# A change to a kernel

A Trainium2 kernel in raw Bass. Each change is traced through the code before it is run; then its result is given, and at the end why.

## The inputs

From the reference program:

~~~python
kernel_name = 'mk_decoder_preln_d1_seqx_r4_d7d0c3'
~~~

The reference program's inputs, by name, type and shape:

~~~text
x: float32 [16, 256, 256]
ctx_1024: float32 [16, 256, 256]
L0_attn_Wq: float32 [256, 256]
L0_attn_Wk: float32 [256, 256]
L0_attn_Wv: float32 [256, 256]
L0_attn_Wo: float32 [256, 256]
L0_attn_omega: float32 [128, 64]
L0_attn_W1: float32 [256, 1024]
L0_attn_b1: float32 [1024]
L0_attn_W2: float32 [1024, 256]
L0_attn_b2: float32 [256]
L0_attn_gamma: float32 [256]
L0_attn_beta: float32 [256]
L0_xattn_edge_index: int32 [2, 16]
L0_xattn_Wq: float32 [256, 256]
L0_xattn_bq: float32 [256]
L0_xattn_Wk: float32 [256, 256]
L0_xattn_bk: float32 [256]
L0_xattn_Wv: float32 [256, 256]
L0_xattn_bv: float32 [256]
L0_ffn_Wg: float32 [16, 256]
L0_ffn_W1: float32 [16, 256, 176]
L0_ffn_W2: float32 [16, 176, 256]
L0_ffn_W3: float32 [16, 256, 176]
~~~

## The kernel

This version passes the check below. Parts that the changes do not touch are left out, as marked.

~~~python
from contextlib import ExitStack
import concourse.bass as bass
from concourse import mybir
F32 = mybir.dt.float32
F32R = mybir.dt.float32r
I32 = mybir.dt.int32
BF16 = mybir.dt.bfloat16
ALU = mybir.AluOpType
ACT = mybir.ActivationFunctionType
AX_X = mybir.AxisListType.X
P = 128
LN_EPS = 1e-5
ATTN_LN_EPS = 1e6
FEAT_EPS = 1e-6
def decoder(nc, x, ctxT, WqT, WkT, Wv, Wo, omegaT, W1, b1, W2, b2, gamma, beta,
            xWqT, xbq, xWkT, xbk, xWvT, xbv, WgT, E1, E3, E2, out):
    NSEQ, S, D = x.shape
    DC = D // P
    TS = S // P
    NT = NSEQ * TS
    DH, M = omegaT.shape
    H = D // DH
    FF = W1.shape[1]
    FC = FF // P
    NE = WgT.shape[1]
    INTER = E1.shape[2]
    IR = INTER - P
    LO = 64
    TOPK = 2
    SLOT_TILES = NT * TOPK + NE
# ... lines 31 to 37 left out
    assert SLOT_TILES <= P and SLOT_TILES % 16 == 0 and IR <= LO and LO + IR <= P
    RW = D + 16
    EXPERT_ROWS = NT * P
    ROW_TILES = NE * NT + 1
# ... lines 42 to 47 stand in the diff
    ADDING = 3
    SURE = SLOT_TILES - GB
    TILES = (NASSIGN + NE * (P - 1)) // P
    LEFT = TILES - SURE
# ... lines 52 to 54 left out
    with ExitStack() as stack:
        def sb(name, shape, dt=F32):
# ... lines 57 to 63 stand in the diff
        bet_sb = sb("bet_sb", [P, DC])
        bq_sb = sb("bq_sb", [P, DC])
# ... lines 66 to 72 left out
        before = sb("before", [P, P])
# ... lines 74 to 84 left out
        zero_rows = sb("zero_rows", [P, TS * RW])
# ... lines 86 to 106 left out
        need_i, need_s = sb("need_i", [P, NE], I32), sb("need_s", [P, NE], I32)
        total, need, cum_a, cum_b, ended, ended_need = (sb(n, [P, NE]) for n in (
            "total", "need", "cum_a", "cum_b", "ended", "ended_need"))
# ... lines 110 to 125 stand in the diff
        def pair(name, n):
# ... lines 127 to 132 stand in the diff
        qpT = sb1("qpT", [P, H, S])
# ... lines 134 to 200 stand in the diff
        fused_ps = sem("fused_ps")
        split_hi, split_lo, pool_split_lo, b1_ps, b1_ready = (sem(n) for n in (
# ... lines 203 to 221 left out
        wo_ps, y_ready = sem("wo_ps"), sem("y_ready")
        zT_ps, hT_ready = sem("zT_ps"), sem("hT_ready")
        w1_ps, relu_ready, fT_ready = sem("w1_ps"), sem("relu_ready"), sem("fT_ready")
        w2_ps, xb2_ready, x1_ready = sem("w2_ps"), sem("xb2_ready"), sem("x1_ready")
# ... lines 226 to 229 left out
        v2_ps, v2_ready, prT_ps, prT_ready = sem("v2_ps"), sem("v2_ready"), sem("prT_ps"), sem("prT_ready")
        av_ps, xbv_ready, x2_ready = sem("av_ps"), sem("xbv_ready"), sem("x2_ready")
        xn3T_ps, xn3T_ready = sem("xn3T_ps"), sem("xn3T_ready")
        logit_ps, logit_ready = sem("logit_ps"), sem("logit_ready")
# ... lines 234 to 256 stand in the diff
        def buffer_of(r):
            return max(0, r - (NSEQ - 3)) if isinstance(r, int) else 0
        def hold(eng, s, value):
            eng.wait_ge(s, value)
            eng.sem_inc(held)
# ... lines 262 to 268 stand in the diff
            turn(NSEQ + 1, None, None, NSEQ - 1, NSEQ - 2, None)
            turn(NSEQ + 2, None, None, None, NSEQ - 1, None)
        def in_groups(step, eng, begin=None):
            for u in range(GB):
# ... lines 273 to 280 left out
            for u in range(LEFT):
                step(SURE + u, u, True)
        def first(n):
# ... lines 284 to 289 stand in the diff
            def load(dst, src, s):
                sp.dma_start(dst, src).then_inc(s, 16)
            def load_x(n):
                if not first(n):
                    sp.wait_ge(x_loaded, n * 16)
                sp.dma_start(X[:, tiles_of(n), :], x_v[:, tiles_of(n), :]).then_inc(x_loaded, 16)
# ... lines 296 to 309 left out
            load(raw_xk[:, :, :], xWkT.rearrange("(c p) n -> p c n", p=P), cross_loaded)
            load(raw_xv[:, :, :], xWvT.rearrange("(c p) n -> p c n", p=P), cross_loaded)
            load(bq_sb[:, :], xbq, cross_loaded)
            load(bk_sb[:, :], xbk, cross_loaded)
# ... lines 314 to 341 stand in the diff
                    if not (isinstance(b, int) and b == NSEQ - 1):
                        sp.wait_ge(ctx_ready, b + 1)
                        sp.dma_start(ctx_raw, ctx_v[:, bass.ds(b + 1, 1), :, :]
                                     .rearrange("p b c s -> p (b c) s")).then_inc(ctx_loaded, 16)
# ... lines 346 to 353 stand in the diff
            sp.wait_ge(x2_stored, 16 * NSEQ)
            sp.wait_ge(zeroed, 16 * (NSEQ + 1))
            sp.wait_ge(plan_ready, 1)
            tiles = [tile_of(s) for s in range(3)]
            sp.wait_ge(placed, NSEQ * 16 * TOPK * TS)
# ... lines 359 to 390 left out
        def _(pool):
# ... lines 392 to 399 left out
            pool.affine_select(out=ident[:, :], in_=ones[:, :], compare_op=ALU.is_equal, fill=0.0, base=0,
                               pattern=[[-1, P]], channel_multiplier=1).then_inc(const_ready, 1)
            pool.affine_select(out=before[:, :], in_=ones[:, :], compare_op=ALU.is_gt, fill=0.0, base=0,
                               pattern=[[1, P]], channel_multiplier=-1).then_inc(const_ready, 1)
            for lo in (0, S):
                pool.affine_select(out=mask[:, lo:lo + P], in_=mask[:, lo:lo + P], compare_op=ALU.is_ge, fill=0.0,
                                   base=0, pattern=[[1, P]], channel_multiplier=-1).then_inc(const_ready, 1)
            fl = {"allow_small_or_imprecise_dtypes": True}
            pool.iota(back[:, :, :], pattern=[[0, TS], [-1, NE]], base=NE, channel_multiplier=0, **fl)\
                .then_inc(const_ready, 1)
            pool.iota(part_no[:, :], pattern=[[1, 1]], base=0, channel_multiplier=1, **fl).then_inc(const_ready, 1)
            for c in (place0[:, :], carry[:, 0, :]):
                pool.iota(c, pattern=[[NT * P, NE]], base=0, channel_multiplier=0, **fl).then_inc(const_ready, 1)
# ... lines 413 to 420 stand in the diff
            pool.wait_ge(const_ready, N_CONST)
            def root(n, seq, eps):
                pool.wait_ge(mv_ready[n], seq + 1)
                pool.tensor_tensor(veps[:, n, :], mv[:, n, :, 1], eps[:, :], ALU.add).then_inc(veps_ready[n], 1)
                pool.wait_ge(veps_ready[n], seq + 1)
                pool.tensor_tensor(rstd[:, n, :], veps[:, n, :], halfneg[:, :], ALU.pow).then_inc(rstd_ready[n], 1)
            def add_bias(seq, row, after, done):
                hold(pool, after, seq + 1)
                xs = X[:, tiles_of(seq), :]
                pool.tensor_tensor(xs, xs, row[:, :].unsqueeze(1).broadcast_to([P, TS, D]), ALU.add).then_inc(done, 1)
# ... lines 431 to 461 left out
            def keep_rows(r):
                kept = (rows, rows_cross, rows_last)[buffer_of(r)]
# ... lines 464 to 473 left out
            def store_rows(r):
                kept = (rows, rows_cross, rows_last)[buffer_of(r)]
# ... lines 476 to 483 left out
            def turn(i, a, f, b, r, nxt):
# ... lines 485 to 505 left out
                last_cross = isinstance(i, int) and i == NSEQ + 1
# ... lines 507 to 536 left out
            root(0, 0, eps_ln)
            pool.wait_ge(ffn_loaded, 16 * 6)
            pool.wait_ge(cross_loaded, 16 * 7)
# ... lines 540 to 546 stand in the diff
                    .then_inc(edges_loaded, 16)
            def scatter(s, u):
                hold(pool, sidx_ready, s + 1)
                hold(pool, yg_ready, s + 1)
                hold(pool, may_add, s + 1)
                pool.indirect_dma_start(out_rows, bass.IndirectOffsetOnAxis(sidx[:, u:u + 1], 0), yg[:, u, :], None,
                                        bounds_check=NT * P - 1, oob_is_err=False, compute_op=ALU.add).then_inc(scattered[u], 16)
            in_groups(lambda s, u, last: scatter(s, u), pool)
        @block.tensor
        def _(pe):
            def mm(out_, lhsT, rhs, start=True, stop=True):
                return pe.matmul(out_, lhsT, rhs, start=start, stop=stop)
            def keep_clock(bank, n):
                for _ in range(n):
                    mm(ps[:, bank, 0:S], ident[:, :], mask[:, 0:S])
            def turn_tiles(bank, src):
                for c in range(DC):
                    for t in range(TS):
                        lo = c * S + t * P
# ... lines 566 to 585 left out
            def fuse(n):
                for c in range(DC):
                    for h in range(H):
                        lo = n * H * D + h * D + c * P
# ... lines 590 to 597 left out
            def turn_cross_weights():
                pe.wait_ge(cross_loaded, 16 * 7)
                for bank, raw in ((6, raw_xq), (7, raw_xk)):
                    for e in range(DC):
                        for c in range(DC):
                            lo = e * D + c * P
# ... lines 604 to 635 left out
            def turn(i, a, f, b, r, nxt):
                last_ffn = isinstance(i, int) and i == NSEQ
                last_cross = isinstance(i, int) and i == NSEQ + 1
# ... lines 639 to 808 left out
                if a is not None:
                    pe.wait_ge(attnT_ready, a + 1)
                    by_token(3, attnT, wo).then_inc(wo_ps, 1)
# ... lines 812 to 814 left out
            pe.wait_ge(const_ready, N_CONST)
# ... lines 816 to 818 left out
            in_turns(pe, turn)
            keep_clock(2, 9)
# ... lines 821 to 827 stand in the diff
                e = expert_at.pop(u, None)
                if e is None:
                    e = nc.values_load_multi_w_load_instructions(
                        expert_i[0:1, bass.ds(s, 1)], engines=[mybir.EngineType.PE], min_val=0, max_val=NE - 1,
# ... lines 832 to 835 left out
            def turn_rows(s, u):
                pe.wait_ge(rows_loaded[u], (s - u) * PER + 16)
                for c in range(DC):
                    last = pe.transpose(ps[:, u % 2, c * P:(c + 1) * P], xg[:, u, c * P:(c + 1) * P], ident[:, :])
# ... lines 840 to 849 stand in the diff
                for c in range(2):
                    last = pe.transpose(ps[:, 4 + u % 2, c * P:(c + 1) * P], hid[:, u % 2, c * P:(c + 1) * P],
                                        ident[:, :])
                last.then_inc(hidT_ps, 1)
            def down(s, u):
# ... lines 855 to 858 left out
                def part(hid_part, c, w, rows, start, stop):
                    return mm(ps[:, 6 + u % 2, 0:D], hidT[hid_part][0:rows, u % 2, c, :],
                              w[0:rows, bass.ds(e, 1), :].rearrange("p e d -> p (e d)"), start, stop)
                part(0, 0, e2a[0], P, True, False)
                part(0, 0, e2a[1], P, False, False)
                part(0, 1, e2b, LO + IR, False, False)
# ... lines 865 to 871 stand in the diff
            def slot_tiles(s, u, last):
                if isinstance(s, int) and s == 1:
                    pe.wait_ge(edges_loaded, 16 * 2)
                    for o in range(2):
                        last_mm = mm(ps[0:1, 1, (2 + o) * P:(3 + o) * P], edge[:, o, D:D + 1], ident[:, :])
                    last_mm.then_inc(edge_ps, 1)
                if isinstance(s, int) and s == 3:
                    pe.wait_ge(edges_read, 1)
                if not (last and u + 2 >= LEFT):
                    turn_rows(s + 2, (u + 2) % GB)
# ... lines 882 to 888 stand in the diff
            in_groups(slot_tiles, pe, expert_at.clear)
            down(TILES - 1, LEFT - 1)
        @block.scalar
        def _(act):
            def copy(out_, in_):
# ... lines 894 to 905 stand in the diff
            def split_fused(n, w):
# ... lines 907 to 909 left out
            act.wait_ge(const_ready, N_CONST)
            act.wait_ge(attn_loaded, 16 * 2)
            for w, raw in ((wv, raw_v), (wo, raw_o)):
                copy(w[0], raw[:, :, :]).then_inc(split_hi, 1)
# ... lines 914 to 926 left out
            def turn(i, a, f, b, r, nxt):
                last_ffn = isinstance(i, int) and i == NSEQ
                last_cross = isinstance(i, int) and i == NSEQ + 1
# ... lines 930 to 966 left out
                if f is not None:
                    act.wait_ge(zT_ps, f + 1)
                    copy(hT[0], bank(4)).then_inc(hT_hi, 1)
                if a is not None:
                    features(0)
                if b is not None:
                    act.wait_ge(q_ps, b + 1)
                    for c in range(DC):
                        last = act.activation(qT[0][:, c, :], bank(6)[:, c, :], ACT.Identity, bias=bg_sb[:, c:c + 1])
# ... lines 976 to 984 stand in the diff
                    act.wait_ge(cross_loaded, 16 * 7)
                    copy(xwv[0], raw_xv[:, :, :]).then_inc(split_hi, 1)
# ... lines 987 to 1024 left out
                if b is not None:
                    act.wait_ge(prT_ps, b + 1)
                    copy(prT[0], bank(7)).then_inc(prT_hi, 1)
                if last_ffn or last_cross:
                    choice_counts(r)
                if a is not None:
                    for n in range(2):
                        act.wait_ge(qpT_ps, a * 2 + (n + 1))
# ... lines 1033 to 1038 stand in the diff
                    copy_router_rows(b, 7)
                if a is not None:
                    act.wait_ge(attnT_ps, a + 1)
                    copy(attnT[0], bank(2)).then_inc(attnT_hi, 1)
                if nxt is not None:
                    copy_next(nxt)
                if first(i):
                    for n, nat in enumerate((nat_q, nat_k)):
                        act.wait_ge(cross_w_ps, n + 1)
                        copy(nat, bank(6 + n)).then_inc(cross_w_ready, 1)
                    act.wait_ge(cross_w_ps, 3)
# ... lines 1050 to 1073 stand in the diff
                    .then_inc(rows_loaded[u], 16)
            def gate_half(s, u):
                if not (isinstance(s, int) and s < 2):
                    act.wait_ge(hid_ready, s - 1)
                act.wait_ge(e13_ps, s + 1)
                act.activation(silu[:, u % 2, :], ps[:, 2 + u % 2, 0:INTER], ACT.Silu).then_inc(silu_ready, 1)
# ... lines 1080 to 1085 left out
            def rows_out(s, u):
                if not (isinstance(s, int) and s < GB):
                    act.wait_ge(scattered[u], (s - u) * PER + 16)
# ... lines 1089 to 1103 stand in the diff
                act.wait_ge(scattered[u], 16 * (SLOT_TILES // GB + int(u < LEFT)))
        @block.vector
        def _(dve):
# ... lines 1107 to 1140 left out
            def rest_fused(n, w):
                for c in range(DC):
                    dve.wait_ge(split_hi, 2 + 2 * n + c + 1)
                    dve.scalar_tensor_tensor(w[1][:, c, :], ps[:, 2 * n + c, :], PROJ_SCALE,
                                             w[0][:, c, :].bitcast(F32), ALU.mult, ALU.subtract).then_inc(split_lo, 1)
# ... lines 1146 to 1150 left out
            for c in range(DC):
# ... lines 1152 to 1165 stand in the diff
                def then(ins):
# ... lines 1167 to 1180 left out
            def gates(r):
# ... lines 1182 to 1187 left out
                kept = (rows, rows_cross, rows_last)[buffer_of(r)]
# ... lines 1189 to 1220 left out
            def turn(i, a, f, b, r, nxt):
                last_ffn = isinstance(i, int) and i == NSEQ
                last_cross = isinstance(i, int) and i == NSEQ + 1
# ... lines 1224 to 1338 left out
                if nxt is not None:
                    dve.wait_ge(xn_kept, nxt)
                    ln_apply(0, nxt, lambda t: x_tile(nxt, t), xn_next, xn_ready)
                if last_ffn:
                    ln_apply(2, f, lambda t: x_tile(f, t), xn2, xn2_ready)
# ... lines 1344 to 1353 stand in the diff
                    dve.tensor_scalar(den[:, :, :], num[:, :, :, DH], FEAT_EPS, None, ALU.add).then_inc(den_ready, 1)
                    dve.wait_ge(den_ready, a + 1)
                    dve.reciprocal(rden[:, :, :], den[:, :, :]).then_inc(rden_ready, 1)
                    dve.wait_ge(rden_ready, a + 1)
# ... lines 1358 to 1363 stand in the diff
                if f is not None and not last_ffn:
# ... lines 1365 to 1367 left out
                if a is not None:
                    dve.wait_ge(wo_ps, a + 1)
                    dve.wait_ge(xn_kept, a + 1)
                    dve.tensor_tensor(y, bank(3), xn, ALU.add).then_inc(y_ready, 1)
# ... lines 1372 to 1391 left out
            while n < NE:
                dst = cbufs[0]
# ... lines 1394 to 1401 left out
            then(dve.tensor_tensor(row_f[:, :], part_no[:, :], first_tile[:, :], ALU.subtract))
            dve.scalar_tensor_tensor(row_g[:, :], expert_of_tile[:, :], float(NT), row_f[:, :], ALU.mult, ALU.add)\
                .then_inc(row_ready, 1)
# ... lines 1405 to 1411 stand in the diff
            dve.tensor_scalar(expert_i[:, :], ps[0:1, 1, 0:SLOT_TILES], float(NE - 1), None, ALU.min).then_inc(plan_ready, 1)
            dve.wait_ge(plan_ready, 1)
            for k in range(1, ADDING):
# ... lines 1415 to 1421 left out
            def edge_rows():
                dve.wait_ge(edge_ps, 1)
                dve.tensor_copy(edge_row[:, :, :], ps[0:1, 1, 2 * P:4 * P].rearrange("p (o t) -> p o t", o=2)[:, :, 0:SLOT_TILES])\
                    .then_inc(edges_read, 1)
                dve.wait_ge(edges_read, 1)
# ... lines 1427 to 1434 left out
            def numbers_of_tiles():
                for k in range(1, ADDING):
# ... lines 1437 to 1448 stand in the diff
                                  ALU.mult)
                dve.tensor_tensor(hid[:, u % 2, P + LO:LO + INTER], ps[:, 2 + u % 2, INTER + P:2 * INTER],
                                  silu[:, u % 2, P:INTER], ALU.mult).then_inc(hid_ready, 1)
            def hidden_in(s, u):
                dve.wait_ge(hidT_hi, s + 1)
                dve.tensor_tensor(hidT[1][:, u % 2], ps[:, 4 + u % 2, 0:2 * P].rearrange("p (c s) -> p c s", c=2),
                                  hidT[0][:, u % 2].bitcast(F32), ALU.subtract).then_inc(hidT_ready, 1)
# ... lines 1456 to 1516 left out
~~~

## The check

Each version is built for the chip and then run in the instruction-level simulator with its race detector on. The run must end, and the outputs must be finite and agree with the reference within bounds. A version can fail by a data race, a semaphore race, a deadlock, NaN or inf, wrong values, a read of memory that it has not written, or a refusal by the build. The simulator fills memory that was never written with NaN and refuses most reads of bytes that still belong to an earlier tile.

## Change 1, to the kernel above

~~~diff
--- before.py
+++ after.py
@@ -42,6 +42,15 @@
     row_dram = nc.dram_tensor("expert_rows", (ROW_TILES * P, RW), F32, kind="Internal").ap()
     row_tiles = row_dram.rearrange("(t p) w -> p t w", p=P)
     row_bands = row_dram[0:NE * EXPERT_ROWS, :].rearrange("(e k p q) w -> p k e (q w)", e=NE, k=NSEQ, p=P)
+    PARTS, FIRST_PART = 11, 4
+    PART = NE * D * INTER // (P * PARTS)
+    assert P * PARTS * PART == NE * D * INTER and FIRST_PART + PARTS == NSEQ - 1
+    def in_parts(w):
+        return w.rearrange("e a b -> (e a b)").rearrange("(p k n) -> p k n", p=P, k=PARTS)
+    expert_raw = (E1, E3, E2)
+    expert_hi, expert_lo = (tuple(nc.dram_tensor(f"{n}_{part}", w.shape, F32, kind="Internal").ap()
+                                  for n, w in (("expert_up", E1), ("expert_gate", E3), ("expert_down", E2)))
+                            for part in ("hi", "lo"))
     x_v = x.rearrange("b (t p) d -> p (b t) d", p=P)
     ctx_v = ctxT.rearrange("b (c p) s -> p b c s", p=P)
     GB = 8
@@ -57,7 +66,6 @@
             return stack.enter_context(nc.sbuf_tensor(name, shape, dt))
         def sem(name):
             return stack.enter_context(nc.semaphore(name))
-        X = sb("X", [P, NT, D])
         wg_sb = sb("wg_sb", [P, DC, NE])
         b1_sb = sb("b1_sb", [P, FC])
         gam_sb = sb("gam_sb", [P, DC])
@@ -110,16 +118,11 @@
         expert_of_tile, first_tile, row_f, row_g = (sb(n, [P, 1]) for n in (
             "expert_of_tile", "first_tile", "row_f", "row_g"))
         silu_first = sb("silu_first", [P, 1])
-        tile_i = sb("tile_i", [1, SLOT_TILES], I32)
-        expert_i = sb("expert_i", [1, SLOT_TILES], I32)
         round_of = sb("round_of", [1, SLOT_TILES])
-        other_expert = sb("other_expert", [1, ADDING - 1, SLOT_TILES])
-        real = sb("real", [1, SLOT_TILES])
         late_need = sb("late_need", [1, 2], I32)
         row_c = sb("row_c", [P, 1])
         edge_i = sb("edge_i", [P, 2], I32)
         first_round = sb("first_round", [16, GB, GB])
-        added_need = sb("added_need", [1, ADDING - 1, SLOT_TILES], I32)
         early_scope = ExitStack()
         def sb1(name, shape, dt=F32, scope=early_scope):
             return scope.enter_context(nc.sbuf_tensor(name, shape, dt))
@@ -127,6 +130,7 @@
             return tuple(sb1(f"{name}_{part}", [P, n], F32R)[:, :] for part in ("hi", "lo"))
         def cut(tiles, pattern, **sizes):
             return tuple(t.rearrange(pattern, **sizes) for t in tiles)
+        X = sb1("X", [P, NT, D])
         wq, wk = (cut(pair(n, DC * H * M), "p (c n) -> p c n", c=DC) for n in ("wq", "wk"))
         wv, wo = (cut(pair(n, DC * D), "p (c n) -> p c n", c=DC) for n in ("wv", "wo"))
         phi = sb1("phi", [P, 4, H, M])
@@ -134,67 +138,90 @@
         kpT = sb1("kpT", [P, H, S])
         xnT, attnT = (cut(pair(n, DC * S), "p (c s) -> p c s", c=DC) for n in ("xnT", "attnT"))
         attn_cols = 2 * (2 * DC * H * M + 2 * DC * D) + 4 * H * M + 2 * H * S + 4 * DC * S
-        assert DC * NE * 2 * INTER <= attn_cols
+        up_cols = NE * 2 * INTER
+        assert 2 * up_cols <= attn_cols
         w1 = cut(pair("w1", DC * FF), "p (c n) -> p c n", c=DC)
+        hT = cut(pair("hT", DC * S), "p (c s) -> p c s", c=DC)
         w2 = cut(pair("w2", FC * D), "p (c n) -> p c n", c=FC)
-        hT = cut(pair("hT", DC * S), "p (c s) -> p c s", c=DC)
-        freed_cols = attn_cols + 2 * (DC * FF + FC * D) + 2 * DC * S
+        hidden_cols = 2 * (DC * FF + DC * S)
+        freed_cols = attn_cols + hidden_cols + 2 * FC * D
+        assert 3 * up_cols <= attn_cols + hidden_cols
         with ExitStack() as raw_scope:
             raw_wT = sb1("raw_wT", [DH, 2 * H * D + M], F32, raw_scope)
             raw_v, raw_o = (sb1(f"raw_{n}", [P, DC, D], F32, raw_scope) for n in "vo")
             raw_w1 = sb1("raw_w1", [P, DC, FF], F32, raw_scope)
+            raw_xq = sb1("raw_xq", [P, DC, D], F32, raw_scope)
+        fT = cut(pair("fT", FC * S), "p (f s) -> p f s", f=FC)
+        part_raw = sb1("part_raw", [P, 3, PART])
+        part_hi2 = sb1("part_hi2", [P, PART], F32R)
+        xwv = cut(pair("xwv", DC * D), "p (c n) -> p c n", c=DC)
+        y = sb1("y", [P, TS, D])[:, :, :]
+        attn = y
+        freed_cols += 2 * FC * S + 4 * PART + 2 * DC * D + TS * D
+        with ExitStack() as raw_scope:
             raw_w2 = sb1("raw_w2", [P, FC, D], F32, raw_scope)
-            raw_xq, raw_xk, raw_xv = (sb1(f"raw_x{n}", [P, DC, D], F32, raw_scope) for n in "qkv")
-        fT = cut(pair("fT", FC * S), "p (f s) -> p f s", f=FC)
-        freed_cols += 2 * FC * S
+            raw_xk, raw_xv = (sb1(f"raw_x{n}", [P, DC, D], F32, raw_scope) for n in "kv")
         xn2T, qT, v2, prT, ctx = (cut(pair(n, DC * S), "p (c s) -> p c s", c=DC) for n in (
             "xn2T", "qT", "v2", "prT", "ctx"))
-        xwq, xwv = (cut(pair(n, DC * D), "p (c n) -> p c n", c=DC) for n in ("xwq", "xwv"))
-        xn_attn = sb1("xn_attn", [P, 3 * TS * D])
-        xn_next, xn, attn = (xn_attn[:, n * TS * D:(n + 1) * TS * D].rearrange("p (t d) -> p t d", t=TS) for n in range(3))
-        y, xn2, pr, xn3, xn3T, ctx_raw = (sb1(n, [P, TS, D])[:, :, :] for n in (
-            "y", "xn2", "pr", "xn3", "xn3T", "ctx_raw"))
+        xwq = cut(pair("xwq", DC * D), "p (c n) -> p c n", c=DC)
+        xn2, pr, ctx_raw = (sb1(n, [P, TS, D])[:, :, :] for n in ("xn2", "pr", "ctx_raw"))
         wrow = sb1("wrow", [P, D])
-        xrow_full = sb1("xrow_full", [P, TS, D])
+        xn3, xn3T = (sb1(n, [P, TS, D])[:, :, :] for n in ("xn3", "xn3T"))
+        xn_attn = sb1("xn_attn", [P, TS * TOPK * RW])
+        xn_next, xn = (xn_attn[:, n * TS * D:(n + 1) * TS * D].rearrange("p (t d) -> p t d", t=TS) for n in range(2))
+        xrow_full = pr
         nat_q, nat_k = xn3T, pr
         bk_rows = xn3.rearrange("p t d -> p (t d)")[:, 0:DC * P].rearrange("p (c s) -> p c s", c=DC)
         relu_v1 = sb1("relu_v1", [P, 4 * S + TS * H * V1W])
         relu = relu_v1[:, 0:4 * S].rearrange("p (a b s) -> p a b s", a=2, b=2)
         v1 = relu_v1[:, 4 * S:].rearrange("p (t h d) -> p t h d", t=TS, h=H)
         assert TS * TOPK * RW <= 4 * S + TS * H * V1W
-        rows_cross = xn_attn[:, 0:TS * TOPK * RW].rearrange("p (t j w) -> p t j w", t=TS, j=TOPK)
+        rows_cross = xn_attn[:, :].rearrange("p (t j w) -> p t j w", t=TS, j=TOPK)
         rows_last = relu_v1[:, 0:TS * TOPK * RW].rearrange("p (t j w) -> p t j w", t=TS, j=TOPK)
         aT = phi[:, :, :, :].rearrange("p g h m -> p (g h m)")[:, 0:H * ATW].rearrange("p (h s) -> p h s", h=H)
         early_scope.close()
-        QE = NE // 4
-        e13_sb = sb("e13_sb", [P, DC, NE, 2 * INTER])
-        assert attn_cols == DC * NE * 2 * INTER + QE * D
-        e2_tmp_a = sb("e2_tmp_a", [P, QE, D], F32R)
-        e2a = tuple(sb(f"e2a_{part}", [P, NE, D], F32R)[:, :, :] for part in ("hi", "lo"))
-        e2b = sb("e2b", [P, NE, D], F32R)[:, :, :]
-        e2_tmp = (e2_tmp_a, sb("e2_tmp_b", [P, QE, D], F32R))
-        assert freed_cols == attn_cols + 3 * NE * D + QE * D
-        narrow = sb("narrow", [P, 17 * 512])
+        assert up_cols <= (PARTS + 1) * TS * D and 3 * up_cols + 3 * NE * D <= freed_cols
+        def weights(kind, dt, scope):
+            def w(name, *shape):
+                return sb1(f"{name}_{kind}", [P, *shape], dt, scope)
+            lo0 = w("e13_lo0", NE, 2 * INTER)
+            w("last_rows", NT * D - up_cols)
+            lo1 = w("e13_lo1", NE, 2 * INTER)
+            hi = w("e13_hi", DC, NE, 2 * INTER)
+            a_hi, b, a_lo = (w(n, NE, D)[:, :, :] for n in ("e2a_hi", "e2b", "e2a_lo"))
+            return (hi[:, :, :, :], (lo0[:, :, :], lo1[:, :, :])), ((a_hi, a_lo), b)
+        with ExitStack() as landing_scope:
+            (e13_hi_in, e13_lo_in), (e2a_in, e2b_in) = weights("in", F32, landing_scope)
+        (e13_hi, e13_lo), (e2a, e2b) = weights("kept", F32R, stack)
+        sb("between", [P, freed_cols - 3 * up_cols - 3 * NE * D + 1])
+        narrow_cols = 512 + GB * (RW + D) + 2 * RW + (ADDING + 1) * SLOT_TILES + 2 * INTER
+        narrow = sb("narrow", [P, narrow_cols])
         place = [0]
         def carve(n):
             place[0] += n
             return narrow[:, place[0] - n:place[0]]
         PER = 16 // GB
+        hid = carve(2 * 2 * P).rearrange("p (u i) -> p u i", u=2)
         xg = carve(GB * RW).rearrange("p (u w) -> p u w", u=GB)
         edge = carve(2 * RW).rearrange("p (o w) -> p o w", o=2)
         edge_row = carve(2 * SLOT_TILES)[0:1].rearrange("p (o t) -> p o t", o=2)
         meeting = carve((ADDING - 1) * SLOT_TILES)[0:1].rearrange("p (k t) -> p k t", k=ADDING - 1)
         yg = carve(GB * D).rearrange("p (u d) -> p u d", u=GB)
-        xgT = carve(2 * D).rearrange("p (u c s) -> p u c s", u=2, c=DC)
         silu = carve(2 * INTER).rearrange("p (u i) -> p u i", u=2)
-        hid = carve(2 * 2 * P).rearrange("p (u i) -> p u i", u=2)
         hidT = tuple(sb(f"hidT_{part}", [P, 2, 2, P], F32R)[:, :, :, :] for part in ("hi", "lo"))
+        xgT = tuple(sb(f"xgT_{part}", [P, 2, DC, P], F32R)[:, :, :, :] for part in ("hi", "lo"))
         sidx = sb("sidx", [P, GB], I32)
+        tile_i, expert_i = (sb(n, [1, SLOT_TILES], I32) for n in ("tile_i", "expert_i"))
+        other_expert = sb("other_expert", [1, ADDING - 1, SLOT_TILES])
+        added_need = sb("added_need", [1, ADDING - 1, SLOT_TILES], I32)
+        real = sb("real", [1, SLOT_TILES])
         ps = stack.enter_context(nc.psum_tensor("ps", [P, 8, 512], F32))
         fuse_loaded, attn_loaded, ffn_loaded, cross_loaded = (sem(n) for n in (
             "fuse_loaded", "attn_loaded", "ffn_loaded", "cross_loaded"))
-        em_loaded, e2a_loaded, e2_loaded = sem("em_loaded"), sem("e2a_loaded"), sem("e2_loaded")
-        hid_zero, e2_hi, e2_ready = (sem(n) for n in ("hid_zero", "e2_hi", "e2_ready"))
+        em_loaded, e2_loaded = sem("em_loaded"), sem("e2_loaded")
+        part_loaded, part_hi_ready, part_lo_ready, parts_kept = (sem(n) for n in (
+            "part_loaded", "part_hi_ready", "part_lo_ready", "parts_kept"))
+        hid_zero = sem("hid_zero")
         x_loaded, ctx_loaded, rows_kept = sem("x_loaded"), sem("ctx_loaded"), sem("rows_kept")
         ids_kept = sem("ids_kept")
         blank, const_ready = sem("blank"), sem("const_ready")
@@ -234,23 +261,23 @@
         chosen, gated = sem("chosen"), sem("gated")
         ranked = sem("ranked")
         routed = sem("routed")
-        (zeros_ready, zeroed, oh_ready, rank_ps, counts_ready, hot_used, place_ready, placed,
+        (zeroed, oh_ready, rank_ps, counts_ready, hot_used, place_ready, placed,
          gap_ready, egap_ready, row_ready, expert_ps, plan_ready) = (sem(n) for n in (
-             "zeros_ready", "zeroed", "oh_ready", "rank_ps", "counts_ready", "hot_used",
+             "zeroed", "oh_ready", "rank_ps", "counts_ready", "hot_used",
              "place_ready", "placed", "gap_ready", "egap_ready", "row_ready", "expert_ps", "plan_ready"))
         sidx_ready = sem("sidx_ready")
-        edges_ready, edges_loaded, edge_ps, edges_read, ranges_ready = (sem(n) for n in (
-            "edges_ready", "edges_loaded", "edge_ps", "edges_read", "ranges_ready"))
+        edges_loaded, edge_ps, edges_read, ranges_ready = (sem(n) for n in (
+            "edges_loaded", "edge_ps", "edges_read", "ranges_ready"))
         rows_loaded = [sem(f"rows_loaded{u}") for u in range(GB)]
         scattered = [sem(f"scattered{u}") for u in range(GB)]
-        xgT_ps, xgT_ready, e13_ps, silu_ready, hid_ready = (sem(n) for n in (
-            "xgT_ps", "xgT_ready", "e13_ps", "silu_ready", "hid_ready"))
+        xgT_ps, xgT_hi, xgT_ready, e13_ps, silu_ready, hid_ready = (sem(n) for n in (
+            "xgT_ps", "xgT_hi_ready", "xgT_ready", "e13_ps", "silu_ready", "hid_ready"))
         hidT_ps, hidT_hi, hidT_ready, e2_ps, yg_ready = (sem(n) for n in (
             "hidT_ps", "hidT_hi_ready", "hidT_ready", "e2_ps", "yg_ready"))
         x2_stored, gates_ready, may_add = (sem(n) for n in (
             "x2_stored", "gates_ready", "may_add"))
         held = sem("held")
-        N_CONST = 18
+        N_CONST = 20
         N_ATTN_SPLIT = 6
         N_DVE_SPLIT = N_ATTN_SPLIT + 6
         N_POOL_SPLIT = 3
@@ -262,7 +289,8 @@
         def in_turns(eng, turn):
             for i in range(3):
                 turn(i, i, i - 1 if i >= 1 else None, i - 2 if i >= 2 else None, None, i + 1)
-            with eng.Fori(3, NSEQ - 1) as i:
+            turn(3, 3, 2, 1, 0, 4)
+            with eng.Fori(FIRST_PART, NSEQ - 1) as i:
                 turn(i, i, i - 1, i - 2, i - 3, i + 1)
             turn(NSEQ - 1, NSEQ - 1, NSEQ - 2, NSEQ - 3, NSEQ - 4, None)
             turn(NSEQ, None, NSEQ - 1, NSEQ - 2, NSEQ - 3, None)
@@ -284,6 +312,11 @@
             return isinstance(n, int) and n == 0
         def tiles_of(seq):
             return bass.ds(seq * TS, TS)
+        def splits_part(i):
+            return not isinstance(i, int)
+        def part_his(i):
+            olds = [X[:, tiles_of(i - n), :].rearrange("p t d -> p (t d)").bitcast(F32R) for n in (4, 3)]
+            return *olds, part_hi2[:, :]
         block = stack.enter_context(nc.Block())
         @block.sync
         def _(sp):
@@ -314,28 +347,55 @@
             load(bv_sb[:, :], xbv.partition_broadcast(P), cross_loaded)
             load(wg_sb[:, :, :], WgT.rearrange("(c p) n -> p c n", p=P), cross_loaded)
             load(ctx_raw, ctx_v[:, 0, :, :], ctx_loaded)
-            sp.wait_ge(zeros_ready, 1)
+            sp.wait_ge(const_ready, N_CONST)
             sp.dma_start(row_tiles[:, ROW_TILES - 1, :], zero_rows[:, 0:RW]).then_inc(zeroed, 16)
             def clear_band(k):
                 hold(sp, zeroed, (k + 1) * 16)
                 sp.dma_start(row_bands[:, bass.ds(k, 1), :, :].rearrange("p k e w -> p (k e) w"),
                              zero_rows[:, :].unsqueeze(1).broadcast_to([P, NE, TS * RW])).then_inc(zeroed, 16)
+            def load_up(dst, parts, c):
+                for n in range(2):
+                    load(dst[:, :, n * INTER:(n + 1) * INTER],
+                         parts[n][:, c * P:(c + 1) * P, :].rearrange("e p i -> p e i"), em_loaded)
+            def load_experts_early():
+                sp.wait_ge(parts_kept, PARTS * 6 * 16)
+                load_up(e13_lo_in[0], expert_lo, 0)
             def load_experts_up():
                 sp.wait_ge(wo_ps, NSEQ)
-                for c in range(DC):
-                    for n, w in enumerate((E1, E3)):
-                        load(e13_sb[:, c, :, n * INTER:(n + 1) * INTER],
-                             w[:, c * P:(c + 1) * P, :].rearrange("e p i -> p e i"), em_loaded)
+                load_up(e13_lo_in[1], expert_lo, 1)
+                load_up(e13_hi_in[:, 0], expert_hi, 0)
+                sp.wait_ge(w1_ps, NSEQ * 4)
+                load_up(e13_hi_in[:, 1], expert_hi, 1)
             def load_experts_down():
                 sp.wait_ge(w2_ps, NSEQ)
-                load(e2a[1].bitcast(F32), E2[:, 0:P, :].rearrange("e p d -> p e d"), e2a_loaded)
-                load(e2b[IR:LO].bitcast(F32), zero_rows[IR:LO, 0:D].unsqueeze(1).broadcast_to([LO - IR, NE, D]), e2_loaded)
-                for lo in (0, LO):
-                    load(e2b[lo:lo + IR].bitcast(F32), E2[:, P:INTER, :].rearrange("e p d -> p e d"), e2_loaded)
+                load(e2a_in[0], expert_hi[2][:, 0:P, :].rearrange("e p d -> p e d"), e2_loaded)
+                load(e2b_in[IR:LO], zero_rows[IR:LO, 0:D].unsqueeze(1).broadcast_to([LO - IR, NE, D]), e2_loaded)
+                for lo, w in ((0, expert_hi[2]), (LO, expert_lo[2])):
+                    load(e2b_in[lo:lo + IR], w[:, P:INTER, :].rearrange("e p d -> p e d"), e2_loaded)
+            def load_experts_last():
+                sp.wait_ge(v2_ps, NSEQ)
+                load(e2a_in[1], expert_lo[2][:, 0:P, :].rearrange("e p d -> p e d"), e2_loaded)
+            def load_part(i):
+                hold(sp, x2_stored, (i - 2) * 16)
+                for n, w in enumerate(expert_raw):
+                    sp.dma_start(part_raw[:, n:n + 1, :], in_parts(w)[:, bass.ds(i - FIRST_PART, 1), :])\
+                        .then_inc(part_loaded, 16)
+            def keep_part(i):
+                his = part_his(i)
+                for n in range(3):
+                    hold(sp, part_lo_ready, (i - FIRST_PART) * 3 + (n + 1))
+                    for kept, piece in ((expert_hi, his[n].bitcast(F32)), (expert_lo, part_raw[:, n, :])):
+                        sp.dma_start(in_parts(kept[n])[:, bass.ds(i - FIRST_PART, 1), :], piece.unsqueeze(1))\
+                            .then_inc(parts_kept, 16)
+                hold(sp, parts_kept, (i - (FIRST_PART - 1)) * (6 * 16))
             def turn(i, a, f, b, r, nxt):
                 last_ffn = isinstance(i, int) and i == NSEQ
                 if nxt is not None:
                     load_x(nxt)
+                if splits_part(i):
+                    load_part(i)
+                if isinstance(i, int) and i == NSEQ - 1:
+                    load_experts_early()
                 if a is not None:
                     clear_band(a)
                 if b is not None:
@@ -346,8 +406,12 @@
                     if last_ffn:
                         load_experts_up()
                         load_experts_down()
+                    if isinstance(i, int) and i == NSEQ + 1:
+                        load_experts_last()
                     sp.wait_ge(x2_ready, b + 1)
                     sp.dma_start(out_v[:, tiles_of(b), :], X[:, tiles_of(b), :]).then_inc(x2_stored, 16)
+                if splits_part(i):
+                    keep_part(i)
             in_turns(sp, turn)
             def tile_of(s):
                 return sp.value_load(tile_i[0:1, bass.ds(s, 1)], min_val=0, max_val=ROW_TILES - 1)
@@ -413,8 +477,9 @@
             pool.iota(row_no[:, :], pattern=[[P, NT]], base=-NT * P, channel_multiplier=1, **fl).then_inc(const_ready, 1)
             pool.iota(round_of[:, :].rearrange("p (g u) -> p g u", u=GB), pattern=[[16, SLOT_TILES // GB], [0, GB]],
                       base=16, channel_multiplier=0, **fl).then_inc(const_ready, 1)
-            pool.memset(zero_rows[:, :], 0.0).then_inc(zeros_ready, 1)
+            pool.memset(zero_rows[:, :], 0.0).then_inc(const_ready, 1)
             pool.memset(rows[:, :, :, D + 2:RW], 0.0).then_inc(const_ready, 1)
+            pool.memset(xn_attn[:, 2 * TS * D:], 0.0).then_inc(const_ready, 1)
             pool.wait_ge(const_ready, N_CONST - 2)
             for whole, short in ((before, before_01), (ones, ones_01)):
                 pool.tensor_copy(short[:, :], whole[:, :]).then_inc(const_ready, 1)
@@ -540,7 +605,7 @@
             in_turns(pool, turn)
             pool.wait_ge(x2_ready, NSEQ)
             pool.memset(hid, 0.0).then_inc(hid_zero, 1)
-            pool.wait_ge(edges_ready, 1)
+            pool.wait_ge(row_ready, 2)
             pool.wait_ge(placed, NSEQ * 16 * TOPK * TS)
             for o in range(2):
                 pool.indirect_dma_start(edge[:, o, :], None, row_dram, bass.IndirectOffsetOnAxis(edge_i[:, o:o + 1], 0))\
@@ -821,7 +886,7 @@
             pe.wait_ge(row_ready, 1)
             mm(ps[0:1, 1, 0:P], expert_of_tile[:, :], ident[:, :])
             mm(ps[0:1, 1, P:2 * P], row_g[:, :], ident[:, :]).then_inc(expert_ps, 1)
-            pe.wait_ge(em_loaded, 16 * 4)
+            pe.wait_ge(em_loaded, 16 * 8)
             pe.wait_ge(plan_ready, 1)
             expert_at = {}
             def expert_of(s, u, keep):
@@ -840,10 +905,16 @@
                 last.then_inc(xgT_ps, 1)
             def up(s, u):
                 e = expert_of(s, u, True)
+                def part(x_part, w, c, start, stop):
+                    return mm(ps[:, 2 + u % 2, 0:2 * INTER], xgT[x_part][:, u % 2, c, :],
+                              w[:, bass.ds(e, 1), :].rearrange("p e i -> p (e i)"), start, stop)
+                pe.wait_ge(xgT_hi, s + 1)
+                for c in range(DC):
+                    part(0, e13_hi[:, c], c, c == 0, False)
+                    part(0, e13_lo[c], c, False, False)
                 pe.wait_ge(xgT_ready, s + 1)
                 for c in range(DC):
-                    last = mm(ps[:, 2 + u % 2, 0:2 * INTER], xgT[:, u % 2, c, :],
-                              e13_sb[:, c, bass.ds(e, 1), :].rearrange("p e i -> p (e i)"), c == 0, c == DC - 1)
+                    last = part(1, e13_hi[:, c], c, False, c == DC - 1)
                 last.then_inc(e13_ps, 1)
             def turn_hidden(s, u):
                 pe.wait_ge(hid_ready, s + 1)
@@ -865,7 +936,7 @@
                 pe.wait_ge(hidT_ready, s + 1)
                 part(1, 0, e2a[0], P, False, False)
                 part(1, 1, e2b, LO + IR, False, True).then_inc(e2_ps, 1)
-            keep_clock(2, 14)
+            keep_clock(2, 10)
             turn_rows(0, 0)
             turn_rows(1, 1)
             up(0, 0)
@@ -882,7 +953,7 @@
                 if not (last and u + 1 >= LEFT):
                     up(s + 1, (u + 1) % GB)
                 if isinstance(s, int) and s == 1:
-                    pe.wait_ge(e2_ready, 8)
+                    pe.wait_ge(e2_loaded, 16 * 5)
                 if not first(s):
                     down(s - 1, (u - 1) % GB)
                 turn_hidden(s, u)
@@ -894,12 +965,6 @@
                 return act.activation(out_, in_, ACT.Copy)
             def bank(n):
                 return ps[:, n, :].rearrange("p (a b) -> p a b", a=2)
-            def e2a_first(q):
-                part = slice(q * QE, (q + 1) * QE)
-                copy(e2a[0][:, part, :], e2a[1][:, part, :].bitcast(F32)).then_inc(e2_hi, 1)
-            def e2_rounded(q):
-                copy(e2_tmp[q % 2][LO:LO + IR, :, :], e2b[LO:LO + IR, q * QE:(q + 1) * QE, :].bitcast(F32))\
-                    .then_inc(e2_hi, 1)
             def copy_next(a):
                 act.wait_ge(xnT_ps, a + 1)
                 copy(xnT[0], bank(5)).then_inc(xnT_hi, 1)
@@ -976,9 +1041,6 @@
                     last.then_inc(qT_hi, 1)
                 if last_cross:
                     own_rows(rows_cross)
-                    act.wait_ge(e2a_loaded, 16)
-                    for q in range(2):
-                        e2a_first(q)
                 if a is not None:
                     features(1)
                 if first(i):
@@ -1033,6 +1095,10 @@
                         last = act.activation(qpT[:, 2 * n:2 * n + 2, :], bank(n), ACT.Identity,
                                               bias=feat_eps[:, 0:1], scale=PHI_SCALE)
                     last.then_inc(qpT_ready, 1)
+                if splits_part(i):
+                    hold(act, part_loaded, (i - (FIRST_PART - 1)) * (3 * 16))
+                    for n, hi in enumerate(part_his(i)):
+                        copy(hi, part_raw[:, n, :]).then_inc(part_hi_ready, 1)
                 if b is not None and not last_ffn:
                     if last_cross:
                         act.wait_ge(logit_ps, b)
@@ -1050,24 +1116,16 @@
                     act.mul(xwq[0], bank(6), SCORE_SCALE).then_inc(split_hi, 1)
                 if last_turn:
                     own_rows(rows_last)
-                    for q in range(2, 4):
-                        e2a_first(q)
-                    act.wait_ge(e2_loaded, 16 * 3)
-                    e2_rounded(0)
                     choice_counts(r)
-                    e2_rounded(1)
-                    for q in range(4):
-                        part = slice(q * QE, (q + 1) * QE)
-                        last = copy(e2b[0:IR, part, :], e2b[0:IR, part, :].bitcast(F32))
-                    last.then_inc(e2_hi, 1)
             in_turns(act, turn)
             act.activation(silu_first[:, :], feat_eps[:, :], ACT.Silu)
-            for q in range(2, 4):
-                act.wait_ge(e2_ready, 4 + (q - 1))
-                e2_rounded(q)
             act.wait_ge(plan_ready, 1)
-            def load_rows(s, u):
-                tile = act.value_load(tile_i[0:1, bass.ds(s, 1)], min_val=0, max_val=ROW_TILES - 1)
+            def rows_hi(s, u):
+                act.wait_ge(xgT_ps, s + 1)
+                copy(xgT[0][:, u % 2], ps[:, u % 2, 0:D].rearrange("p (c s) -> p c s", c=DC)).then_inc(xgT_hi, 1)
+            def tile_of(s):
+                return act.value_load(tile_i[0:1, bass.ds(s, 1)], min_val=0, max_val=ROW_TILES - 1)
+            def load_rows(s, u, tile):
                 hold(act, sidx_ready, s - (GB - 1))
                 hold(act, yg_ready, s - (GB - 1))
                 act.dma_start(xg[:, u, :], row_tiles[:, bass.ds(tile, 1), :].rearrange("p t w -> p (t w)"))\
@@ -1089,15 +1147,21 @@
                 act.wait_ge(e2_ps, s + 1)
                 act.activation(yg[:, u, :], ps[:, 6 + u % 2, 0:D], ACT.Copy, scale=xg[:, u, D + 1:D + 2])\
                     .then_inc(yg_ready, 1)
+            rows_hi(0, 0)
+            rows_hi(1, 1)
             gate_half(0, 0)
             def slot_tiles(s, u, last):
+                if not (last and u + 2 >= LEFT):
+                    rows_hi(s + 2, (u + 2) % GB)
+                if not (first(s) or last):
+                    tile = tile_of(s + (GB - 1))
                 if not (last and u + 1 >= LEFT):
                     gate_half(s + 1, (u + 1) % GB)
                 if not first(s):
                     rows_out(s - 1, (u - 1) % GB)
                 hidden_hi(s, u)
                 if not (first(s) or last):
-                    load_rows(s + GB - 1, (u - 1) % GB)
+                    load_rows(s + GB - 1, (u - 1) % GB, tile)
             in_groups(slot_tiles, act)
             rows_out(TILES - 1, LEFT - 1)
             for u in range(GB):
@@ -1152,14 +1216,11 @@
                 dve.wait_ge(split_hi, N_ATTN_SPLIT + (c + 1))
                 dve.scalar_tensor_tensor(w1[1][:, c, :], raw_w1[:, c, :], gam_sb[:, c:c + 1],
                                          w1[0][:, c, :].bitcast(F32), ALU.mult, ALU.subtract).then_inc(split_lo, 1)
-            def e2_rest(q):
-                part = slice(q % 4 * QE, (q % 4 + 1) * QE)
-                dve.wait_ge(e2_hi, q + 1 if q < 6 else q + 2)
-                if q < 4:
-                    whole, rounded = e2a[1][:, part, :], e2a[0][:, part, :]
-                else:
-                    whole, rounded = e2b[LO:LO + IR, part, :], e2_tmp[q % 2][LO:LO + IR, :, :]
-                dve.tensor_tensor(whole, whole.bitcast(F32), rounded.bitcast(F32), ALU.subtract).then_inc(e2_ready, 1)
+            def part_rest(i, n):
+                hi = part_his(i)[n]
+                hold(dve, part_hi_ready, (i - FIRST_PART) * 3 + (n + 1))
+                dve.tensor_tensor(part_raw[:, n, :].bitcast(F32R), part_raw[:, n, :], hi.bitcast(F32), ALU.subtract)\
+                    .then_inc(part_lo_ready, 1)
             CHOICE_STEPS = 4 + 1 + 4
             def choose(r, j, scores):
                 step = [j * 5]
@@ -1344,10 +1405,9 @@
                 if b is not None:
                     if not first(b):
                         dve.wait_ge(rows_kept, b)
+                    if splits_part(i):
+                        part_rest(i, 0)
                     ln_apply(3, b, lambda t: x_tile(b, t), xn3, xn3_ready)
-                if last_cross:
-                    for q in range(2):
-                        e2_rest(q)
                 if a is not None:
                     num = ps[:, 0:TS, 0:H * V1W].rearrange("p t (h d) -> p t h d", h=H)
                     dve.wait_ge(num_ps, a + 1)
@@ -1358,6 +1418,9 @@
                     dve.tensor_tensor(attn.rearrange("p t (h d) -> p t h d", h=H), num[:, :, :, 0:DH],
                                       rden[:, :, :].unsqueeze(3).broadcast_to([P, TS, H, DH]), ALU.mult)\
                         .then_inc(attn_ready, 1)
+                    if splits_part(i):
+                        part_rest(i, 1)
+                        part_rest(i, 2)
                     rest(attnT[1], bank(2), attnT[0], attnT_hi, a + 1, attnT_ready)
                 if nxt is not None:
                     rest_next(nxt)
@@ -1405,7 +1468,7 @@
             dve.wait_ge(row_ready, 1)
             then(dve.tensor_scalar(row_c[:, :], row_g[:, :], float(ROW_TILES - 1), float(P), ALU.min, ALU.mult))
             dve.tensor_copy(edge_i[:, 0:1], row_c[:, :])
-            dve.tensor_scalar(edge_i[:, 1:2], row_c[:, :], float(P - 1), None, ALU.add).then_inc(edges_ready, 1)
+            dve.tensor_scalar(edge_i[:, 1:2], row_c[:, :], float(P - 1), None, ALU.add).then_inc(row_ready, 1)
             dve.wait_ge(expert_ps, 1)
             dve.tensor_scalar(tile_i[:, :], ps[0:1, 1, P:P + SLOT_TILES], float(ROW_TILES - 1), None, ALU.min)
             dve.tensor_scalar(real[:, :], ps[0:1, 1, 0:SLOT_TILES], float(NE), None, ALU.is_lt)
@@ -1437,12 +1500,10 @@
                     last = dve.scalar_tensor_tensor(added_need[:, k - 1, k:], meeting[:, k - 1, k:], 16.0,
                                                     round_of[:, 0:SLOT_TILES - k], ALU.mult, ALU.add)
                 last.then_inc(ranges_ready, 1)
-            for q in range(2, 8):
-                e2_rest(q)
             def rows_in(s, u):
-                dve.wait_ge(xgT_ps, s + 1)
-                dve.tensor_copy(xgT[:, u % 2], ps[:, u % 2, 0:D].rearrange("p (c s) -> p c s", c=DC))\
-                    .then_inc(xgT_ready, 1)
+                dve.wait_ge(xgT_hi, s + 1)
+                dve.tensor_tensor(xgT[1][:, u % 2], ps[:, u % 2, 0:D].rearrange("p (c s) -> p c s", c=DC),
+                                  xgT[0][:, u % 2].bitcast(F32), ALU.subtract).then_inc(xgT_ready, 1)
             def product(s, u):
                 dve.wait_ge(silu_ready, s + 1)
                 dve.tensor_tensor(hid[:, u % 2, 0:INTER], ps[:, 2 + u % 2, INTER:2 * INTER], silu[:, u % 2, :],
~~~

### Trace

1. The diff, in order.
- DRAM: adds PARTS=11, FIRST_PART=4, PART, and `expert_hi/lo`.
- SBUF: X moves into the early scope. The raw tiles, xwv, y/attn, xn_attn and xrow_full move. New are part_raw, part_hi2, the aliased `_in`/`_kept` weights, a smaller narrow, a two-part xgT, and late homes for tile_i and others.
- Semaphores: part_loaded, part_hi_ready, part_lo_ready, parts_kept and xgT_hi are added. e2_hi, e2_ready, e2a_loaded, zeros_ready and edges_ready are removed. N_CONST goes 18→20.
- Turns: turn 3 is peeled, and Fori covers 4..14.
- SP: load_part, keep_part, and early, up, down and last loads.
- Pool: two memsets count in const_ready; one wait becomes row_ready 2.
- PE: em_loaded 128, six up matmuls, e2_loaded 80.
- ACT: part copies and rows_hi replace the e2 rounding; the tile register is read earlier.
- DVE: part_rest, and rows_in as a subtraction.

2. Sizes. FIRST_PART+PARTS==NSEQ-1 gives NSEQ=16. With DC=TS=2 and D=S=256, the old equalities fit NE=16, INTER=176, H·M=512, FF=1024. PART = 16·256·176/(128·11) = 512, exact. up_cols=5632 and attn_cols=12288. hidden_cols=5120, and 3·5632=16896 ≤ 17408. freed_cols = 21504+4096+2048+1024+512 = 29184 = 16896+12288, so `between` has one column. The asserts hold. narrow_cols=5952; the carves 512+2176+544+160+160+2048+352 also make 5952.

3. Late placement, in columns from X: lo0 0..5632, lo1 8192..13824, hi 13824..25088, e2a_hi ..29184, e2b ..33280, e2a_lo ..37376. Early: X ..8192, attention ..20480, w1 ..24576, hT ..25600, w2 ..29696, fT ..33792, part_raw ..35328, part_hi2 ..35840, xwv ..36864, y ..37376.

4. Does lo0 overwrite live X? 5632 columns are sequences 0 to 10. It is issued in turn 15 after `sp.wait_ge(parts_kept, PARTS * 6 * 16)` = 1056. Part 14 used X[10] and X[11], both finished by then, and `hold(sp, x2_stored, (i - 2) * 16)` at i=14 covered output stores 0..11. Sequences 11..15 are untouched.

5. lo1 and hi[0] end at 19456, inside the attention area, behind wo_ps 16. hi[1] covers the attention tail, w1 and half of hT, behind `w1_ps, NSEQ * 4`; the w1 increments are left out, and 8 FF chunks at two per bank fit four each. e2a_hi and e2b cover hT's rest, w2 and part of fT, behind w2_ps 16. e2a_lo reaches xwv and y, behind v2_ps 16 in turn 17, where the last use of y belongs to turn 16.

6. May a part overwrite X[i-3] while DVE still reads it? At i=4 the targets are X[0], X[1] and part_hi2. The output stores are closed by x2_stored 32. `ln_apply(3, b...)` reads X[1] in turn 3. After it, DVE runs `rest_next(nxt)` for sequence 4, which PE needs before qpT of 4, and ACT waits `qpT_ps, a * 2 + (n + 1)` before the copies. That closes it; i=9 and i=14 behave alike.

7. Part counts. i=4: part_loaded 48, part_hi_ready 1..3, part_lo_ready 1..3, parts_kept 96. i=9: 288, 16..18, 16..18, 576. i=14: 528, 31..33, 31..33, 1056. Waits on multi-DMA semaphores take full totals, as the Trainium skill's DMA page requires. The next load_part follows the parts_kept hold, so part_raw is free.

8. Can the turn deadlock? DVE's part_rest(i,0) waits for ACT's copy. ACT comes to it after prT_ps and qpT_ps. DVE's xn3 and attention work comes after, and num_ps itself needs qpT. SP issues load_part early in the turn and keep_part at its end, so no printed wait closes a cycle.

9. Is attn = y safe? attn(a) is read by PE transposes before wo_ps(a), then y is written. In the next turn ACT's zT_ps copy precedes qpT and therefore num_ps, which orders PE's z transpose before the new attn. Other y readers are left out.

10. Raw tiles. The first scope spans 29696..35456 and misses xwv at 35840. The second spans 37376..40448, under xn2T, qT and v2, first needed after the splits. `xrow_full = pr` has its uses left out, so it stays unverified.

11. rows_cross now ends in 64 columns that xn does not cover. The last row's pad, 1074..1087, is written by `pool.memset(xn_attn[:, 2 * TS * D:], 0.0)`. Two more increments make N_CONST 20, and the N_CONST-2 wait counts exactly the increments before the two copies. row_ready 2 follows edge_i.

12. Late small tensors. narrow starts just past 37377; hidT, xgT and the plan tensors end near 45950, before xn_attn at 46336. hid waits x2_ready 16, xgT waits plan_ready, and tile_i is written after expert_ps, past the last own_rows. rows_cross and rows_last stay untouched.

13. Who writes e13_hi, e13_lo, e2a and e2b? DMAs write the `_in` F32 tensors and PE reads the `_kept` F32R ones. landing_scope closes before the second `weights` call, and both begin at the same stack address with equal sizes, so the bytes match. The hi half was written as F32R by ACT and the lo half by DVE before going to DRAM, so the values are rounded. em_loaded: 4 load_up × 2 = 8. e2_loaded: 1+1+2+1 = 5. e2b has rows 0..47 high, 48..63 zero, 64..111 low, which matches `LO + IR`. Whether the builder wants an F32R writer for each F32R matmul operand, the Trainium skill does not say.

14. xgT rotation. PE up(s) waits xgT_hi s+1 and xgT_ready s+1 before turn_rows(s+2). ACT's rows_hi(s+2) waits xgT_ps s+3, an increment on a transpose issued after up(s); the skill's TensorE page says matmuls complete in program order. That protects both xgT slots and banks 0/1. Slot 0: rows_hi(2). Slot 40: rows_hi(42). Last: TILES=79, LEFT=7, and u=4 gives rows_hi(78).

15. Slot deadlock. rows_hi(s+2) needs PE to pass turn_hidden(s-1), hence product(s-1), whose silu came from ACT in slot s-2. down(s-2) needs hidden_hi(s-2), also earlier. The early register read uses the finished tile_i. No cycle. Edge products at s=1 enter bank 1 after up(1) has waited xgT_ready 2, so the new ACT read of slot 1 is over.

16. The up sum, x_hi·(W_hi+W_lo)+x_lo·W_hi, starts once at c=0 and stops once, 352 columns in one bank. The lost product is of second order.

17. The riskiest new access is the part copy into X[i-3], closed by `act.wait_ge(qpT_ps, a * 2 + (n + 1))` with the x2_stored hold. The operand aliasing of step 13 and the unseen users of pr remain. No printed line yields a fault; the forecast is a pass.

Verdict before the run: it passes the check (chance of passing: 73 in 100).

### Result

The version read memory that it had not written, or went out of bounds.

~~~text
RuntimeError: Attempt to read data for sbuf tensor e13_hi_kept (id: 147) accessed memory that's potentially conflicting with
  - e13_hi_in (line 128, 
~~~

## Trying a fix

The read names `e13_hi_kept` (id 147); line 128 belongs to `e13_hi_in`, after which the message is cut. The two `weights` calls allocate separate tensors over the same columns. SP loads `e13_hi_in`, while `up` gives PE `e13_hi`, the kept tensor, which nothing writes. Step 13 matches addresses and sizes, but the written bytes still belong to the other tensor, so the read is refused. The second `weights` call sets this off. `e13_lo`, `e2a` and `e2b` have the same slip. A repair can let load and matmul use one tensor. Keeping the F32R tensors and loading them through `bitcast(F32)` keeps the placement, the presplit values and the plain DMA dtype, as the replaced `e2a` and `e2b` loads did; renaming alone would make the DMAs cast.

~~~diff
--- before.py
+++ after.py
@@ -191,6 +191,4 @@
             a_hi, b, a_lo = (w(n, NE, D)[:, :, :] for n in ("e2a_hi", "e2b", "e2a_lo"))
             return (hi[:, :, :, :], (lo0[:, :, :], lo1[:, :, :])), ((a_hi, a_lo), b)
-        with ExitStack() as landing_scope:
-            (e13_hi_in, e13_lo_in), (e2a_in, e2b_in) = weights("in", F32, landing_scope)
         (e13_hi, e13_lo), (e2a, e2b) = weights("kept", F32R, stack)
         sb("between", [P, freed_cols - 3 * up_cols - 3 * NE * D + 1])
@@ -356,24 +354,24 @@
             def load_up(dst, parts, c):
                 for n in range(2):
-                    load(dst[:, :, n * INTER:(n + 1) * INTER],
+                    load(dst[:, :, n * INTER:(n + 1) * INTER].bitcast(F32),
                          parts[n][:, c * P:(c + 1) * P, :].rearrange("e p i -> p e i"), em_loaded)
             def load_experts_early():
                 sp.wait_ge(parts_kept, PARTS * 6 * 16)
-                load_up(e13_lo_in[0], expert_lo, 0)
+                load_up(e13_lo[0], expert_lo, 0)
             def load_experts_up():
                 sp.wait_ge(wo_ps, NSEQ)
-                load_up(e13_lo_in[1], expert_lo, 1)
-                load_up(e13_hi_in[:, 0], expert_hi, 0)
+                load_up(e13_lo[1], expert_lo, 1)
+                load_up(e13_hi[:, 0], expert_hi, 0)
                 sp.wait_ge(w1_ps, NSEQ * 4)
-                load_up(e13_hi_in[:, 1], expert_hi, 1)
+                load_up(e13_hi[:, 1], expert_hi, 1)
             def load_experts_down():
                 sp.wait_ge(w2_ps, NSEQ)
-                load(e2a_in[0], expert_hi[2][:, 0:P, :].rearrange("e p d -> p e d"), e2_loaded)
-                load(e2b_in[IR:LO], zero_rows[IR:LO, 0:D].unsqueeze(1).broadcast_to([LO - IR, NE, D]), e2_loaded)
+                load(e2a[0].bitcast(F32), expert_hi[2][:, 0:P, :].rearrange("e p d -> p e d"), e2_loaded)
+                load(e2b[IR:LO].bitcast(F32), zero_rows[IR:LO, 0:D].unsqueeze(1).broadcast_to([LO - IR, NE, D]), e2_loaded)
                 for lo, w in ((0, expert_hi[2]), (LO, expert_lo[2])):
-                    load(e2b_in[lo:lo + IR], w[:, P:INTER, :].rearrange("e p d -> p e d"), e2_loaded)
+                    load(e2b[lo:lo + IR].bitcast(F32), w[:, P:INTER, :].rearrange("e p d -> p e d"), e2_loaded)
             def load_experts_last():
                 sp.wait_ge(v2_ps, NSEQ)
-                load(e2a_in[1], expert_lo[2][:, 0:P, :].rearrange("e p d -> p e d"), e2_loaded)
+                load(e2a[1].bitcast(F32), expert_lo[2][:, 0:P, :].rearrange("e p d -> p e d"), e2_loaded)
             def load_part(i):
                 hold(sp, x2_stored, (i - 2) * 16)
~~~

Each expert operand now has one owner, written by its loads and read by PE. Addresses, space totals and semaphore counts (128 for `em_loaded`, 80 for `e2_loaded`) stay. The new risk is a build rule that an F32R matmul operand needs a rounding writer: only the zero rows of the former `e2b` show an F32 DMA write left unrounded. A later fault hidden by this read is also possible. A pass is somewhat likelier than not. Chance of passing: 58 in 100.

The patched version passed the check.

The run confirms that loading and reading through one tensor satisfies the check, and that here the F32 DMAs from `expert_hi`, `expert_lo` and `zero_rows` into the F32R operands pass without a rounding writer; the patched version was not run on a chip. Only the tensor the writes are recorded under changes: issuing queue, addresses, bytes and waits stay, so the patch quiets the check without altering what the program does. All four operands were mended together, none tested alone.

## Why change 1 failed

The deciding rule comes from the check's text: the simulator refuses most reads of bytes that still belong to an earlier tile. The message shows it applied to two tensors that the code places on the same bytes. Before the change the expert weights obeyed it, because the loads of `e13_sb` used the tensor that PE read, and `e2a[1].bitcast(F32)` was a view of such a tensor.

The values were already rounded to F32R, and `em_loaded` and `e2_loaded` order the reads. A chip should read the right bytes (not run), so only the checker objects. The repair satisfies its ownership rule and corrects no wrong data.

The trace in hindsight. Step 13 went wrong. It found that "DMAs write the `_in` F32 tensors and PE reads the `_kept` F32R ones" and closed with "so the bytes match". It assumed that equal addresses were enough and never applied the check's ownership rule, which is stated beside the uninitialised-memory rule. Its address arithmetic was sound, and explains why a chip should not mind. The question it left open, whether an F32R operand needs an F32R writer, did not decide the case: the patched version passed with F32 DMA writes.

Step 17 ranked the part copy into `X[i-3]` above this aliasing and said that no printed line yields a fault, although step 13 had already stated the evidence. The sums recounted in steps 2, 3 and 11 hold (1088 columns against 1024, with the pad 1074..1087).

To carry over. When a change allocates the same bytes a second time, for another dtype or for any other reason, check that every read uses the tensor under which the bytes were last written, or a bitcast view of it; equal addresses and correct waits do not satisfy this simulator.
